# Row sums interleaved with the first pass, expert mixing split in two, and a reordered final batch on the Vector engine

A Trainium2 kernel in raw Bass, reviewed for correctness before it was run.

## The reference

~~~python
import numpy as np
import jax
import jax.numpy as jnp
def _softmax(x, axis=-1):
    return jax.nn.softmax(x, axis=axis)
def _gelu(x):
    return jax.nn.gelu(x, approximate=True)
def _silu(x):
    return jax.nn.silu(x)
def _sigmoid(x):
    return jax.nn.sigmoid(x)
def _layernorm(x, axis=-1, eps=1e-05):
    m = jnp.mean(x, axis=axis, keepdims=True)
    v = jnp.var(x, axis=axis, keepdims=True)
    return (x - m) / jnp.sqrt(v + eps)
def _scatter_add(tgt, idx, src, axis=0):
    return tgt.at[idx].add(src)
def _segment_sum(src, seg, n):
    return jax.ops.segment_sum(src, seg, n)
kernel_name = 'mk_adaln_ffn_d1_seqx_r2_a88f7d'
def setup_inputs(seed: int=0):
    np.random.seed(seed)
    _w = jnp.asarray
    def _rec_inputs():
        import jax
        import jax.numpy as jnp
        _rk = jax.random.key(seed)
        x = -0.000125 + 0.9999 * jax.random.normal(jax.random.fold_in(_rk, 1), (32, 128, 2048), jnp.float32)
        _lenS = 128 - jax.random.randint(jax.random.fold_in(_rk, 7), (32,), 0, max(1, 128 // 4) + 1, jnp.int32)
        _lenS2 = 128 - jax.random.randint(jax.random.fold_in(_rk, 8), (32,), 0, max(1, 128 // 4) + 1, jnp.int32)
        cond_128 = 0.0061147 + 1.02565 * jax.random.normal(jax.random.fold_in(_rk, 11), (32, 128), jnp.float32)
        return (x, cond_128)
    x, cond_128 = _rec_inputs()
    def _L0_cond_setup():
        import jax, jax.numpy as jnp
        import numpy as np
        K = 8
        T = 1.0
        D_EMBD = 128
        IN_C = 128
        OUT_C = 128
        BS = 32
        H = 2048
        HID = 128
        key = jax.random.key(seed)
        ks = jax.random.split(key, 10)
        s = lambda fan_in: 1.0 / np.sqrt(fan_in)
        return {'x': jax.random.normal(ks[0], (BS, IN_C, H), dtype=jnp.float32), 'embedding': jax.random.normal(ks[1], (BS, D_EMBD), dtype=jnp.float32), 'W0': jax.random.normal(ks[2], (D_EMBD, HID), dtype=jnp.float32) * s(D_EMBD), 'b0': jnp.zeros((HID,), dtype=jnp.float32), 'W1': jax.random.normal(ks[3], (HID, HID), dtype=jnp.float32) * s(HID), 'b1': jnp.zeros((HID,), dtype=jnp.float32), 'W2': jax.random.normal(ks[4], (HID, K), dtype=jnp.float32) * s(HID), 'b2': jnp.zeros((K,), dtype=jnp.float32), 'weight': jax.random.normal(ks[5], (K, OUT_C, IN_C, 1), dtype=jnp.float32) * s(IN_C), 'bias_k': jax.random.normal(ks[6], (K, OUT_C), dtype=jnp.float32) * 0.1}
    _L0_cond_all = _L0_cond_setup()
    _L0_cond_in = {k: v for k, v in _L0_cond_all.items() if k in ('W0', 'b0', 'W1', 'b1', 'W2', 'b2', 'weight', 'bias_k')}
    del _L0_cond_all
    def _L0_ffn_setup():
        import jax, jax.numpy as jnp
        import numpy as np
        IN_F = 2048
        OUT_F = 2048
        N_CLUSTERS = 64
        THRESHOLD = 0.01
        TEMPERATURE = 0.1
        BATCH, SEQ = (4, 1024)
        key = jax.random.key(seed)
        k1, k2, k3, k4, k5 = jax.random.split(key, 5)
        s = 1.0 / np.sqrt(IN_F)
        return {'input': jax.random.normal(k1, (BATCH, SEQ, IN_F), dtype=jnp.float32), 'weight': jax.random.normal(k2, (OUT_F, IN_F), dtype=jnp.float32) * s, 'bias': jax.random.uniform(k3, (OUT_F,), dtype=jnp.float32, minval=-s, maxval=s), 'centroids': jax.random.normal(k4, (N_CLUSTERS, IN_F), dtype=jnp.float32) * s, 'assignments': jax.random.randint(k5, (OUT_F,), 0, N_CLUSTERS, dtype=jnp.int32)}
    _L0_ffn_all = _L0_ffn_setup()
    _L0_ffn_in = {k: v for k, v in _L0_ffn_all.items() if k in ('weight', 'bias', 'centroids', 'assignments')}
    del _L0_ffn_all
    return {'x': x, 'cond_128': cond_128, 'L0_cond_W0': _L0_cond_in['W0'], 'L0_cond_b0': _L0_cond_in['b0'], 'L0_cond_W1': _L0_cond_in['W1'], 'L0_cond_b1': _L0_cond_in['b1'], 'L0_cond_W2': _L0_cond_in['W2'], 'L0_cond_b2': _L0_cond_in['b2'], 'L0_cond_weight': _L0_cond_in['weight'], 'L0_cond_bias_k': _L0_cond_in['bias_k'], 'L0_ffn_weight': _L0_ffn_in['weight'], 'L0_ffn_bias': _L0_ffn_in['bias'], 'L0_ffn_centroids': _L0_ffn_in['centroids'], 'L0_ffn_assignments': _L0_ffn_in['assignments']}
def reference(x, cond_128, L0_cond_W0, L0_cond_b0, L0_cond_W1, L0_cond_b1, L0_cond_W2, L0_cond_b2, L0_cond_weight, L0_cond_bias_k, L0_ffn_weight, L0_ffn_bias, L0_ffn_centroids, L0_ffn_assignments):
    import jax
    import jax.numpy as jnp
    def _L0_cond_ref(x, embedding, W0, b0, W1, b1, W2, b2, weight, bias_k):
        import jax, jax.numpy as jnp
        import numpy as np
        K = 8
        T = 1.0
        D_EMBD = 128
        IN_C = 128
        OUT_C = 128
        BS = 32
        H = 2048
        HID = 128
        h = jax.nn.gelu(embedding @ W0 + b0, approximate=False)
        h = jax.nn.gelu(h @ W1 + b1, approximate=False)
        att = jax.nn.softmax((h @ W2 + b2) / T, axis=-1)
        agg_w = jnp.einsum('bk,koi->boi', att, weight[..., 0])
        agg_b = att @ bias_k
        out = jnp.einsum('boi,bih->boh', agg_w, x) + agg_b[:, :, None]
        return out
    def _L0_ffn_ref(input, weight, bias, centroids, assignments):
        import jax, jax.numpy as jnp
        import numpy as np
        IN_F = 2048
        OUT_F = 2048
        N_CLUSTERS = 64
        THRESHOLD = 0.01
        TEMPERATURE = 0.1
        BATCH, SEQ = (4, 1024)
        shape = input.shape
        x = input.reshape(-1, shape[-1])
        dots = jax.nn.softmax(x @ centroids.T / TEMPERATURE, axis=-1)
        hits = dots > THRESHOLD
        query_sel = jnp.any(hits, axis=1)
        cluster_sel = jnp.any(hits, axis=0)
        row_sel = cluster_sel[assignments]
        dense = x @ weight.T + bias
        out = jnp.where(query_sel[:, None] & row_sel[None, :], dense, jnp.zeros((), dense.dtype))
        return out.reshape(*shape[:-1], -1)
    x = x + _L0_ffn_ref(_L0_cond_ref(x, cond_128, L0_cond_W0, L0_cond_b0, L0_cond_W1, L0_cond_b1, L0_cond_W2, L0_cond_b2, L0_cond_weight, L0_cond_bias_k), L0_ffn_weight, L0_ffn_bias, L0_ffn_centroids, L0_ffn_assignments)
    return x
_drawn_inputs = setup_inputs
def setup_inputs(seed=0):
    import zlib
    import numpy as np
    out = dict(_drawn_inputs(seed))
    spreads = {'L0_cond_b0': (0.0, 0.516), 'L0_cond_b1': (0.0, 0.322), 'L0_cond_b2': (0.0, 0.292)}
    factors = {'L0_ffn_bias': 4.744}
    for name, (base, spread) in spreads.items():
        noise = np.random.default_rng([zlib.crc32(name.encode()), seed]).standard_normal(out[name].shape)
        drawn = base * np.exp(spread * noise) if base else spread * noise
        out[name] = jnp.asarray(drawn.astype(out[name].dtype))
    for name, factor in factors.items():
        out[name] = (out[name] * factor).astype(out[name].dtype)
    return out
~~~

## The kernel before

This version passed the check below.

Parts that the change does not touch are left out, as marked.

~~~python
from contextlib import ExitStack
import numpy as np
import concourse.bass as bass
from concourse import mybir
ALU = mybir.AluOpType
ACT = mybir.ActivationFunctionType
F32 = mybir.dt.float32
F32R = mybir.dt.float32r
BF16 = mybir.dt.bfloat16
I32 = mybir.dt.int32
U8 = mybir.dt.uint8
AX_X = mybir.AxisListType.X
P = 128
BANK = 512
GROUP = 4
THRESHOLD = 0.01
INV_TEMPERATURE = 10.0
def adaln_ffn_kernel(nc, x, xT, w_first, w_second, small_in, wk_T, ffn_bias, assignments, out):
    B, _, H = x.shape
    KT = H // P
    HALF = H // 2
    NC = w_first.shape[2] - HALF
    WIDE = HALF + NC
    NG = KT // GROUP
    K = wk_T.shape[2]
    WSLOTS = 4
    SUMMED = [t for t in range(KT) if t % 8 in (0, 2, 3, 5, 7)]
    TAIL = [(0, BANK), (BANK, BANK + 256), (BANK + 256, HALF)]
    CHUNKS = [[(0, 384), (384, 768), (768, WIDE)], [(0, BANK), (BANK, HALF)]]
    DOTS_AT = CHUNKS[0][2][1] - CHUNKS[0][2][0]
    assert DOTS_AT + NC <= BANK and KT % GROUP == 0 and B % 2 == 0
    with ExitStack() as ctx:
        def sb(name, shape, dt):
            return ctx.enter_context(nc.sbuf_tensor(name, shape, dt))
        def sem(name):
            return ctx.enter_context(nc.semaphore(name))
# ... lines 37 to 77 left out
        b0_sb, b1_sb, b2_sb, bkT = cut["b0"], cut["b1"], cut["b2"][0:1, :], cut["bias_k_T"]
        h1 = early[:, 384:384 + B]
        h2 = early[:, 416:416 + B]
        ident = early[0:B, 448:448 + B]
        att_max = early[0:B, 480:481]
        att_neg = early[0:B, 481:482]
        att_sum = early[0:B, 482:483]
        att_inv = early[0:B, 483:484]
        att_exp = early[0:B, 484:484 + K]
        att = early[0:B, 492:492 + K]
        att_diag = early[0:B, 512:512 + B * K]
        agg_b_term = early[:, 768:768 + B * K]
        assign_bc = first_half[:, 1, :].bitcast(I32)
        z_ps = [ctx.enter_context(nc.psum_tensor(f"z_ps{i}", [P, 3, BANK], F32)) for i in range(2)]
        d_ps = ctx.enter_context(nc.psum_tensor("d_ps", [P, 2, BANK], F32))
        h1_ps, h2_ps = d_ps[:, 0, 0:32], d_ps[:, 0, 32:64]
        logit_ps = d_ps[0:B, 0, 64:64 + K]
        att_ps = d_ps[:, 1, 0:B * K]
        dram_half = nc.dram_tensor("dense_first_half", [B, P, HALF], F32, kind="Internal").ap()
        x_start_in = [sem(f"x_start_in{g}") for g in range(KT // GROUP)]
        x_raw_in = sem("x_raw_in")
        w_raw_in = [sem(f"w_raw_in{i}") for i in range(WSLOTS)]
        small_done = sem("small_done")
        bias_in = sem("bias_in")
        wk_in = sem("wk_in")
        assign_in = sem("assign_in")
        half_out = [sem(f"half_out{i}") for i in range(2)]
        rest_in = [sem(f"rest_in{i}") for i in range(2)]
        out_done = [sem(f"out_done{i}") for i in range(2)]
        ones_ready = sem("ones_ready")
        zero_ready = sem("zero_ready")
        ident_ready = sem("ident_ready")
        cluster_id_ready = sem("cluster_id_ready")
# ... lines 111 to 152 left out
        hits_merged = sem("hits_merged")
        any_hit_doubled = sem("any_hit_doubled")
        counts_made = sem("counts_made")
        sel_ready = sem("sel_ready")
        mask_made = sem("mask_made")
        mask_ready = sem("mask_ready")
        offset_ready = sem("offset_ready")
        half_ready = sem("half_ready")
        masked_ready = sem("masked_ready")
        half_masked = sem("half_masked")
        out_ready = sem("out_ready")
        tail_z = sem("tail_z")
        tail_hi = sem("tail_hi")
        tail_lo = sem("tail_lo")
        tail_dense = sem("tail_dense")
        tail_offset = sem("tail_offset")
        tail_masked_offset = sem("tail_masked_offset")
        tail_scale = sem("tail_scale")
        tail_half_masked = sem("tail_half_masked")
        tail_half_ready = sem("tail_half_ready")
        tail_base = sem("tail_base")
        tail_scaled = sem("tail_scaled")
        tail_ready = sem("tail_ready")
        tail_out = sem("tail_out")
        def slot(t, width):
            return stage[:, (t % WSLOTS) * WIDE:(t % WSLOTS) * WIDE + width]
        def rest(par):
            return stage[:, par * H:(par + 1) * H]
        def width_of(t):
            return WIDE if t < KT else HALF
        def xg(t, g):
# ... lines 184 to 188 left out
        def _(sp):
            def load_x(b, s):
                sp.wait_ge(x_lo_ready, NG * s)
                sp.dma_start(x_raw[:, :, :], xT[b, :, :, :]).then_inc(x_raw_in, 16)
            def load_w(t):
                if t >= WSLOTS and t != KT:
                    sp.wait_ge(w_lo_ready, t - WSLOTS + 1)
                if WSLOTS <= t < KT and t - WSLOTS in SUMMED:
                    sp.wait_ge(w_summed, SUMMED.index(t - WSLOTS) + 1)
                src = w_first[t, :, :] if t < KT else w_second[t - KT, :, :]
                sp.dma_start(slot(t, width_of(t)), src).then_inc(w_raw_in[t % WSLOTS], 16)
            def load_for_sum(n):
                sp.wait_ge(w_summed, n + len(SUMMED))
                sp.dma_start(slot(0, HALF), w_second[n, :, :]).then_inc(sum_raw_in, 16)
            def store_half(b, par):
                sp.wait_ge(half_ready, b + 1)
                sp.dma_start(dram_half[b, :, :], first_half[:, par, :]).then_inc(half_out[par], 16)
            def load_rest(b, par):
                sp.dma_start(rest(par), x[b, :, :]).then_inc(rest_in[par], 16)
                sp.dma_start(first_half[:, par, :], dram_half[b, :, :]).then_inc(rest_in[par], 16)
            def store_out(b, par):
                sp.wait_ge(out_ready, b + 1)
                sp.dma_start(out[b, :, :], rest(par)).then_inc(out_done[par], 16)
            for t in range(KT):
                if t % GROUP == 0:
                    g = t // GROUP
                    sp.dma_start(xg(x_raw, g), xg(xT[0], g)).then_inc(x_start_in[g], 16)
                load_w(t)
                if t == 0:
                    sp.dma_start(packed, small_in).then_inc(small_done, 16)
            sp.dma_start(wk[:, :, :], wk_T).then_inc(wk_in, 16)
            load_x(1, 1)
            sp.dma_start(bias_bc[:, :], ffn_bias[0:HALF].partition_broadcast(P)).then_inc(bias_in, 16)
            for g in range(2):
                sp.dma_start(assign_bc[g * NC:(g + 1) * NC, :],
                             assignments[g * HALF:(g + 1) * HALF].partition_broadcast(NC)).then_inc(assign_in, 16)
            sp.wait_ge(w_lo_ready, KT)
            def step_first(b, par):
# ... lines 227 to 232 left out
            with sp.Fori(0, B // 2 - 2) as pair:
# ... lines 234 to 236 left out
                step_first(b + 1, 0)
            sp.wait_ge(w_summed, len(SUMMED) + KT)
            for t in range(KT, KT + GROUP):
                load_w(t)
# ... lines 241 to 248 left out
            sp.wait_ge(offset_ready, B)
            sp.dma_start(bias_bc[:, :], ffn_bias[HALF:H].partition_broadcast(P)).then_inc(bias_in, 16)
            sp.wait_ge(w_lo_ready, 2 * KT)
            for par in range(2):
                sp.wait_ge(half_out[par], turn(B - 2 + par, par))
            load_rest(0, 0)
            def step_second(b, par):
                load_x(b + 1, B + b + 1)
                if not isinstance(b, int) or b >= 2:
# ... lines 258 to 269 left out
            sp.wait_ge(tail_half_ready, 1)
            sp.dma_start(out[B - 1, :, 0:HALF], rest(1)[:, 0:HALF]).then_inc(tail_out, 16)
            for c, (a, e) in enumerate(TAIL):
                sp.wait_ge(tail_ready, c + 1)
                sp.dma_start(out[B - 1, :, HALF + a:HALF + e], rest(1)[:, HALF + a:HALF + e]).then_inc(tail_out, 16)
            sp.wait_ge(out_done[0], turn(B - 2, 0))
            sp.wait_ge(out_done[1], turn(B - 3, 1))
            sp.wait_ge(tail_out, 16 * (1 + len(TAIL)))
        @block.gpsimd
        def _(pool):
            nc.gpsimd.memset(ones, 1.0).then_inc(ones_ready, 1)
            nc.gpsimd.memset(ident, 0.0).then_inc(zero_ready, 1)
            pool.wait_ge(zero_ready, 1)
# ... lines 283 to 299 left out
            def add_tile(n):
                pool.wait_ge(w_summed, n + len(SUMMED))
                pool.wait_ge(sum_raw_in, 16 * n + 16)
                nc.gpsimd.tensor_tensor(w_sum[:, 0:HALF], w_sum[:, 0:HALF], slot(0, HALF), ALU.add).then_inc(w_summed, 1)
            pool.wait_ge(rowsum_made, 1)
            pool.wait_ge(sum_raw_in, 16)
            nc.gpsimd.tensor_copy(w_sum[:, 0:HALF], slot(0, HALF)).then_inc(w_summed, 1)
            add_tile(1)
            with pool.Fori(0, B // 2 - 2) as pair:
                add_tile(pair + 2)
        @block.scalar
        def _(act):
            def split_w(t):
                width = width_of(t)
                act.wait_ge(w_raw_in[t % WSLOTS], 16 * (t // WSLOTS + 1))
                if t >= KT and t % GROUP == 0:
                    act.wait_ge(tiles_used, NG * (B - 1) + (t - KT) // GROUP + 1)
                nc.scalar.copy(w_hi[:, t % KT, 0:width], slot(t, width)).then_inc(w_hi_ready, 1)
            def split_x(s, g):
                act.wait_ge(x_raw_in, 16 * s)
                act.wait_ge(tiles_used, NG * s - NG + g + 1)
                nc.scalar.copy(xg(x_hi, g), xg(x_raw, g)).then_inc(x_hi_ready, 1)
            def split_z(s, par, phase, wait_before=True):
                act.wait_ge(tiles_used, NG * s + NG)
                if wait_before:
                    act.wait_ge(dense_ready, s)
                if phase == 0:
                    nc.scalar.copy(z_hi[:, 0:768].rearrange("p (a n) -> p a n", a=2), z_ps[par][:, 0:2, 0:384])
                    nc.scalar.copy(z_hi[:, 768:WIDE], z_ps[par][:, 2, 0:WIDE - 768]).then_inc(z_hi_ready, 1)
                else:
                    nc.scalar.copy(z_hi[:, 0:HALF].rearrange("p (a n) -> p a n", a=2),
                                   z_ps[par][:, 0:2, :]).then_inc(z_hi_ready, 1)
            def exp_scores(s):
                act.wait_ge(neg_max_ready, s + 1)
                nc.scalar.activation(probs[:, :], scores[:, :], ACT.Exp, bias=neg_max[:, :],
                                     scale=INV_TEMPERATURE, accum_out=exp_sum[:, :]).then_inc(probs_ready, 1)
            for t in range(KT):
                if t % GROUP == 0:
                    act.wait_ge(x_start_in[t // GROUP], 16)
                    nc.scalar.copy(xg(x_hi, t // GROUP), xg(x_raw, t // GROUP)).then_inc(x_hi_ready, 1)
                split_w(t)
                if t == 2:
                    act.wait_ge(h1_made, 1)
                    act.wait_ge(small_done, 16)
                    nc.scalar.activation(h1, h1_ps, ACT.Gelu, bias=b0_sb).then_inc(h1_ready, 1)
                if t == 4:
                    act.wait_ge(h2_made, 1)
                    nc.scalar.activation(h2, h2_ps, ACT.Gelu, bias=b1_sb).then_inc(h2_ready, 1)
                if t == 8:
                    act.wait_ge(att_neg_ready, 1)
                    nc.scalar.activation(att_exp, logit_ps, ACT.Exp, bias=att_neg,
                                         accum_out=att_sum).then_inc(att_exp_ready, 1)
            for g in range(NG - 1):
                split_x(1, g)
            def step(b, s, par, phase, last=False):
                split_z(s - 1, 1 - par, phase)
                split_x(s, NG - 1)
# ... lines 357 to 393 left out
            for c, (a, e) in enumerate(TAIL):
                act.wait_ge(tail_z, c + 1)
                nc.scalar.copy(z_hi[:, a:e], z_ps[1][:, c, 0:e - a]).then_inc(tail_hi, 1)
        @block.vector
        def _(dve):
            def split_w(t):
                width = width_of(t)
                dve.wait_ge(w_hi_ready, t + 1)
                nc.vector.tensor_tensor(w_lo[:, t % KT, 0:width], slot(t, width),
                                        w_hi[:, t % KT, 0:width].bitcast(F32), ALU.subtract).then_inc(w_lo_ready, 1)
            def split_x(s, g):
                dve.wait_ge(x_hi_ready, NG * s + g + 1)
                nc.vector.tensor_tensor(xg(x_lo, g), xg(x_raw, g), xg(x_hi, g).bitcast(F32),
                                        ALU.subtract).then_inc(x_lo_ready, 1)
            def split_z(s, par, phase):
                dve.wait_ge(z_hi_ready, s + 1)
                if phase == 0:
                    nc.vector.tensor_tensor(z_lo[:, 0:768].rearrange("p (a n) -> p a n", a=2),
                                            z_ps[par][:, 0:2, 0:384],
                                            z_hi[:, 0:768].bitcast(F32).rearrange("p (a n) -> p a n", a=2),
                                            ALU.subtract)
                    nc.vector.tensor_tensor(z_lo[:, 768:WIDE], z_ps[par][:, 2, 0:WIDE - 768],
                                            z_hi[:, 768:WIDE].bitcast(F32), ALU.subtract).then_inc(z_lo_ready, 1)
                else:
                    nc.vector.tensor_tensor(z_lo[:, 0:HALF].rearrange("p (a n) -> p a n", a=2),
                                            z_ps[par][:, 0:2, :],
                                            z_hi[:, 0:HALF].bitcast(F32).rearrange("p (a n) -> p a n", a=2),
                                            ALU.subtract).then_inc(z_lo_ready, 1)
            def mix_weights(b, s, first=False, outs=None):
                if outs is not None:
                    dve.wait_ge(out_ready, outs)
                if not first:
                    dve.wait_ge(dense_ready, s)
                att_b = att_bc[:, bass.ds(b * K, K)].unsqueeze(1).broadcast_to([P, P, K])
                nc.vector.tensor_tensor(temp[:, :].rearrange("p (o k) -> p o k", k=K), wk[:, :, :], att_b,
                                        ALU.mult).then_inc(agg_terms, 1)
                dve.wait_ge(agg_terms, s + 1)
                nc.vector.tensor_reduce(agg_w[:, :], temp[:, :].rearrange("p (o k) -> p o k", k=K), AX_X,
                                        ALU.add).then_inc(agg_summed, 1)
                dve.wait_ge(agg_summed, s + 1)
                nc.vector.tensor_copy(agg_hi[:, :], agg_w[:, :]).then_inc(agg_hi_ready, 1)
                dve.wait_ge(agg_hi_ready, s + 1)
                nc.vector.tensor_tensor(agg_lo[:, :], agg_w[:, :], agg_hi[:, :].bitcast(F32),
                                        ALU.subtract).then_inc(agg_ready, 1)
            def start_softmax(b, par):
                dve.wait_ge(dots_ready, b + 1)
                nc.vector.scalar_tensor_tensor(out=scores[:, :], in0=rowsum[:, HALF:WIDE],
                                               scalar=agg_b[:, bass.ds(b, 1)],
                                               in1=z_ps[par][:, 2, DOTS_AT:DOTS_AT + NC],
                                               op0=ALU.mult, op1=ALU.add).then_inc(scores_ready, 1)
                dve.wait_ge(scores_ready, b + 1)
                nc.vector.tensor_reduce(row_max[:, :], scores[:, :], AX_X, ALU.max).then_inc(row_max_ready, 1)
                dve.wait_ge(row_max_ready, b + 1)
                nc.vector.tensor_scalar(neg_max[:, :], row_max[:, :], -INV_TEMPERATURE, None,
                                        ALU.mult).then_inc(neg_max_ready, 1)
            def find_hits(b):
                dve.wait_ge(probs_ready, b + 1)
                nc.vector.reciprocal(exp_inv[:, :], exp_sum[:, :]).then_inc(exp_inv_ready, 1)
                dve.wait_ge(exp_inv_ready, b + 1)
                nc.vector.tensor_scalar(probs[:, :], probs[:, :], exp_inv[:, 0:1], THRESHOLD,
                                        ALU.mult, ALU.is_gt).then_inc(hit_ready, 1)
                dve.wait_ge(hit_ready, b + 1)
                nc.vector.tensor_reduce(query_sel[:, bass.ds(b, 1)], probs[:, :], AX_X, ALU.max)
                nc.vector.tensor_tensor(any_hit[:, 0, :], any_hit[:, 0, :], probs[:, :],
                                        ALU.max).then_inc(hits_merged, 1)
            def make_offset(dst, b, s):
                nc.vector.scalar_tensor_tensor(out=dst, in0=rowsum[:, 0:HALF], scalar=agg_b[:, bass.ds(b, 1)],
                                               in1=bias_bc[:, :], op0=ALU.mult, op1=ALU.add).then_inc(offset_ready, 1)
                dve.wait_ge(offset_ready, s + 1)
            def dense_of(dst, s, ready):
                dve.wait_ge(dense_ready, s + 1)
                nc.vector.tensor_tensor(dst, dst, d_ps[:, :, :].rearrange("p a n -> p (a n)"),
                                        ALU.add).then_inc(ready, 1)
            def finish_first(b, par):
                if not isinstance(b, int) or b >= 2:
                    dve.wait_ge(half_out[par], turn(b, par) - 16)
                make_offset(first_half[:, par, :], b, b)
                dense_of(first_half[:, par, :], b, half_ready)
            def finish_second(b, s, par):
                rows = rest(par)
                dense_of(temp[:, :], s, dense_drained)
                dve.wait_ge(dense_drained, b + 1)
                nc.vector.scalar_tensor_tensor(out=temp[:, :], in0=temp[:, :], scalar=query_sel[:, bass.ds(b, 1)],
                                               in1=row_mask[:, HALF:H], op0=ALU.mult,
                                               op1=ALU.mult).then_inc(masked_ready, 1)
                dve.wait_ge(rest_in[par], 2 * turn(b, par))
                nc.vector.scalar_tensor_tensor(out=first_half[:, par, :], in0=first_half[:, par, :],
                                               scalar=query_sel[:, bass.ds(b, 1)], in1=row_mask[:, 0:HALF],
                                               op0=ALU.mult, op1=ALU.mult).then_inc(half_masked, 1)
                dve.wait_ge(half_masked, b + 1)
                nc.vector.tensor_tensor(rows[:, 0:HALF], rows[:, 0:HALF], first_half[:, par, :], ALU.add)
                dve.wait_ge(masked_ready, b + 1)
                nc.vector.tensor_tensor(rows[:, HALF:H], rows[:, HALF:H], temp[:, :], ALU.add).then_inc(out_ready, 1)
            def copy_rowsum(phase):
                dve.wait_ge(rowsum_made, phase + 1)
                if phase == 0:
                    nc.vector.tensor_copy(rowsum[:, HALF:WIDE], z_ps[1][:, 2, 0:NC]).then_inc(cluster_sum_ready, 1)
                nc.vector.tensor_copy(rowsum[:, 0:HALF],
                                      d_ps[:, :, :].rearrange("p a n -> p (a n)")).then_inc(rowsum_ready, 1)
            nc.vector.memset(any_hit[:, :, :], 0.0).then_inc(any_hit_zeroed, 1)
            for t in range(KT):
# ... lines 495 to 497 left out
                if t == 7:
                    dve.wait_ge(logits_made, 1)
                    nc.vector.tensor_reduce(att_max, logit_ps, AX_X, ALU.max).then_inc(att_max_ready, 1)
                    dve.wait_ge(att_max_ready, 1)
                    nc.vector.tensor_scalar(att_neg, att_max, -1.0, None, ALU.mult).then_inc(att_neg_ready, 1)
                if t == 10:
                    dve.wait_ge(att_exp_ready, 1)
                    nc.vector.reciprocal(att_inv, att_sum).then_inc(att_inv_ready, 1)
                    dve.wait_ge(att_inv_ready, 1)
                    nc.vector.tensor_scalar(att, att_exp, att_inv, None, ALU.mult).then_inc(att_ready, 1)
                    dve.wait_ge(att_ready, 1)
                    dve.wait_ge(ident_ready, 1)
                    nc.vector.tensor_tensor(att_diag.rearrange("p (b k) -> p b k", k=K),
                                            ident.unsqueeze(2).broadcast_to([B, B, K]),
                                            att.unsqueeze(1).broadcast_to([B, B, K]),
                                            ALU.mult).then_inc(att_diag_ready, 1)
                if t == 13:
                    dve.wait_ge(att_spread, 1)
                    nc.vector.tensor_copy(att_bc[:, :], att_ps).then_inc(att_bc_ready, 1)
                    dve.wait_ge(att_bc_ready, 1)
                    terms = agg_b_term.rearrange("p (b k) -> p b k", k=K)
                    nc.vector.tensor_tensor(terms, att_bc[:, :].rearrange("p (b k) -> p b k", k=K),
                                            bkT.unsqueeze(1).broadcast_to([P, B, K]),
                                            ALU.mult).then_inc(agg_b_terms, 1)
                    dve.wait_ge(agg_b_terms, 1)
                    nc.vector.tensor_reduce(agg_b[:, :], terms, AX_X, ALU.add).then_inc(agg_b_ready, 1)
            dve.wait_ge(agg_b_ready, 1)
            dve.wait_ge(wk_in, 16)
            mix_weights(0, 0, first=True)
            split_x(1, 0)
            copy_rowsum(0)
            for g in range(1, NG - 1):
                split_x(1, g)
            dve.wait_ge(assign_in, 32)
            dve.wait_ge(cluster_id_ready, 2)
            nc.vector.tensor_scalar(onehot[:, :], assign_bc, cluster_id[:, 0:1], None,
                                    ALU.is_equal).then_inc(onehot_ready, 1)
            dve.wait_ge(onehot_ready, 1)
            dve.wait_ge(rowsum_ready, 1)
            dve.wait_ge(bias_in, 16)
            dve.wait_ge(any_hit_zeroed, 1)
            def step_first(b, par):
                split_z(b - 1, 1 - par, 0)
                split_x(b, NG - 1)
# ... lines 542 to 574 left out
            dve.wait_ge(hits_merged, B)
            nc.vector.tensor_copy(any_hit[:, 1, :], any_hit[:, 0, :]).then_inc(any_hit_doubled, 1)
            split_x(B + 1, 1)
            mix_weights(0, B)
            split_x(B + 1, 2)
            dve.wait_ge(counts_made, 1)
            nc.vector.tensor_scalar(sel_bc[:, :], z_ps[0][:, 2, 0:P], 0.5, None, ALU.is_gt).then_inc(sel_ready, 1)
            copy_rowsum(1)
            dve.wait_ge(rowsum_ready, 2)
            dve.wait_ge(bias_in, 32)
            def copy_mask(half):
                for c in range(2):
                    at = half * HALF + c * BANK
                    dve.wait_ge(mask_made, 2 * (1 - half) + c + 1)
                    nc.vector.tensor_copy(row_mask[:, at:at + BANK], z_ps[c][:, 2, :]).then_inc(mask_ready, 1)
            def step_second(b, par, last=False):
                s = b + B
                split_z(s - 1, 1 - par, 1)
                split_x(s, NG - 1)
                make_offset(temp[:, :], b - 1, s - 1)
                if not last:
                    split_x(s + 1, 0)
                if isinstance(b, int) and b == 1:
                    for half in (1, 0):
                        copy_mask(half)
                    dve.wait_ge(mask_ready, 4)
                finish_second(b - 1, s - 1, 1 - par)
                if not last:
                    split_x(s + 1, 1)
                mix_weights(b, s, outs=b)
                if not last:
                    split_x(s + 1, 2)
            step_second(1, 1)
            step_second(2, 0)
            with dve.Fori(0, B // 2 - 2) as pair:
                b = 2 * pair + 3
                step_second(b, 1)
                step_second(b + 1, 0)
            step_second(B - 1, 1, last=True)
            rows, scale = rest(1), first_half[:, 0, :]
            sel = query_sel[:, B - 1:B]
            dve.wait_ge(agg_ready, 2 * B)
            nc.vector.scalar_tensor_tensor(out=temp[:, :], in0=rowsum[:, 0:HALF], scalar=agg_b[:, B - 1:B],
                                           in1=bias_bc[:, :], op0=ALU.mult, op1=ALU.add).then_inc(tail_offset, 1)
            dve.wait_ge(out_ready, B - 1)
            nc.vector.tensor_scalar(scale, row_mask[:, HALF:H], sel, None, ALU.mult).then_inc(tail_scale, 1)
            dve.wait_ge(rest_in[1], 2 * turn(B - 1, 1))
            nc.vector.scalar_tensor_tensor(out=first_half[:, 1, :], in0=first_half[:, 1, :], scalar=sel,
                                           in1=row_mask[:, 0:HALF], op0=ALU.mult,
                                           op1=ALU.mult).then_inc(tail_half_masked, 1)
            dve.wait_ge(tail_offset, 1)
            dve.wait_ge(tail_scale, 1)
            nc.vector.tensor_tensor(temp[:, :], temp[:, :], scale, ALU.mult).then_inc(tail_masked_offset, 1)
            dve.wait_ge(tail_half_masked, 1)
            nc.vector.tensor_tensor(rows[:, 0:HALF], rows[:, 0:HALF], first_half[:, 1, :],
                                    ALU.add).then_inc(tail_half_ready, 1)
            dve.wait_ge(tail_masked_offset, 1)
            nc.vector.tensor_tensor(rows[:, HALF:H], rows[:, HALF:H], temp[:, :], ALU.add).then_inc(tail_base, 1)
            def tail_split(c):
                a, e = TAIL[c]
                dve.wait_ge(tail_hi, c + 1)
                nc.vector.tensor_tensor(z_lo[:, a:e], z_ps[1][:, c, 0:e - a], z_hi[:, a:e].bitcast(F32),
                                        ALU.subtract).then_inc(tail_lo, 1)
            def tail_finish(c):
                a, e = TAIL[c]
                dve.wait_ge(tail_dense, c + 1)
                nc.vector.tensor_tensor(temp[:, a:e], z_ps[0][:, c, 0:e - a], scale[:, a:e],
                                        ALU.mult).then_inc(tail_scaled, 1)
                dve.wait_ge(tail_scaled, c + 1)
                nc.vector.tensor_tensor(rows[:, HALF + a:HALF + e], rows[:, HALF + a:HALF + e], temp[:, a:e],
                                        ALU.add).then_inc(tail_ready, 1)
            tail_split(0)
            dve.wait_ge(tail_base, 1)
            tail_split(1)
            tail_finish(0)
            tail_split(2)
            tail_finish(1)
            tail_finish(2)
        @block.tensor
        def _(pe):
            def group(s, par, phase, g, w_tile=None, small=None):
                pe.wait_ge(x_lo_ready, NG * s + g + 1)
                if g == 0 and (not isinstance(s, int) or s >= 2):
                    pe.wait_ge(z_lo_ready, s - 1)
                    if phase == 0:
                        pe.wait_ge(scores_ready, s - 1)
                for k in range(g * GROUP, (g + 1) * GROUP):
                    if w_tile is not None:
                        pe.wait_ge(w_lo_ready, w_tile + k + 1)
# ... lines 664 to 668 left out
                    if small is not None and k == (g + 1) * GROUP - 1:
                        last.then_inc(tiles_used, 1)
                        small(k)
                    elif k == (g + 1) * GROUP - 1:
                        last.then_inc(tiles_used, 1)
                    elif small is not None:
                        small(k)
            def mixed(dst, a, e):
                for n, (wt, zt) in enumerate(((agg_hi, z_hi), (agg_hi, z_lo), (agg_lo, z_hi))):
                    last = nc.tensor.matmul(dst, wt[:, :], zt[:, a:e], start=(n == 0), stop=(n == 2))
                return last
            def mix(s, par, phase):
                pe.wait_ge(agg_ready, s + 1)
                pe.wait_ge(z_lo_ready, s + 1)
                if phase == 0:
                    mixed(z_ps[par][:, 2, DOTS_AT:DOTS_AT + NC], HALF, WIDE).then_inc(dots_ready, 1)
                for c in range(2):
                    last = mixed(d_ps[:, c, :], c * BANK, (c + 1) * BANK)
                last.then_inc(dense_ready, 1)
            def sum_rows(phase):
                parts = [(d_ps[:, 0, :], 0, BANK), (d_ps[:, 1, :], BANK, HALF)]
                if phase == 0:
                    parts.append((z_ps[1][:, 2, 0:NC], HALF, WIDE))
                    for t in range(KT):
                        if t not in SUMMED:
                            for wt in (w_hi, w_lo):
                                for dst, a, e in parts:
                                    nc.tensor.matmul(dst, ones_r[:, :], wt[:, t, a:e],
                                                     start=(t == 1 and wt is w_hi), stop=False)
                pe.wait_ge(w_summed, len(SUMMED) + KT * phase)
                for dst, a, e in parts:
                    last = nc.tensor.matmul(dst, ones, w_sum[:, a:e], start=(phase == 1), stop=True)
                last.then_inc(rowsum_made, 1)
            def small(k):
                if k == 0:
                    pe.wait_ge(small_done, 16)
                    nc.tensor.matmul(h1_ps, w0_sb, cond_sb, start=True, stop=True).then_inc(h1_made, 1)
                if k == 3:
                    pe.wait_ge(h1_ready, 1)
                    nc.tensor.matmul(h2_ps, w1_sb, h1, start=True, stop=True).then_inc(h2_made, 1)
                if k == 6:
                    pe.wait_ge(h2_ready, 1)
                    pe.wait_ge(ones_ready, 1)
                    nc.tensor.matmul(logit_ps, h2, w2_sb, start=True, stop=False)
                    nc.tensor.matmul(logit_ps, ones[0:1, 0:B], b2_sb, start=False, stop=True).then_inc(logits_made, 1)
                if k == 12:
                    pe.wait_ge(att_diag_ready, 1)
                    nc.tensor.matmul(att_ps, ones[0:B, :], att_diag, start=True, stop=True).then_inc(att_spread, 1)
            for g in range(NG):
                group(0, 0, 0, g, w_tile=0, small=small)
            pe.wait_ge(att_bc_ready, 1)
            sum_rows(0)
            def step_first(b, par):
                group(b, par, 0, 0)
                pe.wait_ge(rowsum_ready, 1)
                if not isinstance(b, int) or b >= 2:
                    pe.wait_ge(half_ready, b - 1)
                mix(b - 1, 1 - par, 0)
                for g in range(1, NG):
                    group(b, par, 0, g)
            pe.wait_ge(cluster_sum_ready, 1)
            step_first(1, 1)
            step_first(2, 0)
            with pe.Fori(0, B // 2 - 2) as pair:
                b = 2 * pair + 3
                step_first(b, 1)
                step_first(b + 1, 0)
# ... lines 736 to 743 left out
            nc.tensor.matmul(z_ps[0][:, 2, 0:P], any_hit[:, :, :].rearrange("p a n -> p (a n)"), ones,
                             start=True, stop=True).then_inc(counts_made, 1)
            pe.wait_ge(half_ready, B)
            sum_rows(1)
            def make_mask(half):
                rows = slice(half * NC, (half + 1) * NC)
                for c in range(2):
                    if half == 0:
                        pe.wait_ge(mask_ready, c + 1)
                    nc.tensor.matmul(z_ps[c][:, 2, :], sel_bc[rows, :], onehot[rows, c * BANK:(c + 1) * BANK],
                                     start=True, stop=True).then_inc(mask_made, 1)
            def step_second(b, par):
                first = isinstance(b, int) and b == 1
                group(b + B, par, 1, 0)
# ... lines 758 to 774 left out
            def tail_mix(c):
                a, e = TAIL[c]
                pe.wait_ge(tail_lo, c + 1)
                pe.wait_ge(agg_ready, 2 * B)
                pe.wait_ge(z_lo_ready, 2 * B - 1)
                mixed(z_ps[0][:, c, 0:e - a], a, e).then_inc(tail_dense, 1)
            for c, (a, e) in enumerate(TAIL):
                if c == 0:
                    pe.wait_ge(z_lo_ready, 2 * B - 2)
                    pe.wait_ge(mask_ready, 4)
                for k in range(KT):
                    if c == 0 and k % GROUP == 0:
                        pe.wait_ge(x_lo_ready, NG * (2 * B - 1) + k // GROUP + 1)
                    for xt, wt in ((x_hi, w_hi), (x_hi, w_lo), (x_lo, w_hi)):
                        last = nc.tensor.matmul(z_ps[1][:, c, 0:e - a], xt[:, k, :], wt[:, k, a:e],
                                                start=(k == 0 and xt is x_hi and wt is w_hi),
                                                stop=(k == KT - 1 and xt is x_lo))
                    if c == 0 and k == KT // 2:
                        pe.wait_ge(dense_drained, B - 2)
                        mix(2 * B - 2, 0, 1)
                last.then_inc(tail_z, 1)
                if c >= 1:
                    tail_mix(c - 1)
# ... lines 798 to 800 left out
def kernel(**inputs):
# ... lines 802 to 804 left out
    B, T, H = x.shape
# ... lines 806 to 808 left out
    K = inputs["L0_cond_W2"].shape[1]
# ... lines 810 to 838 left out
    for name, a in arrays.items():
        feed[f"in_{name}"] = np.ascontiguousarray(a)
        a = feed[f"in_{name}"]
        args.append(nc.dram_tensor(f"in_{name}", a.shape, mybir.dt.from_np(a.dtype), kind="ExternalInput").ap())
    args.append(nc.dram_tensor("out", x.shape, F32, kind="ExternalOutput").ap())
# ... lines 844 to 847 left out
~~~

## The change

The change shortens three serial stretches. The row-sum matmuls move into the first batch's tile loop, so the small conditioning matmuls give up `d_ps` and use banks 0 and 1 of `z_ps[1]`. Weight mixing is split into `sum_experts`, which can run early because it scratches in the dead `w_sum`, and `split_agg`, which alone waits for the matmuls that read the previous weights. The last batch is written out by hand so that its mask, offset and half-row work fill waits on the tensor engine, with the finished `x_raw` as scratch.

~~~diff
--- before.py
+++ after.py
@@ -89,11 +89,11 @@
         agg_b_term = early[:, 768:768 + B * K]
         assign_bc = first_half[:, 1, :].bitcast(I32)
         z_ps = [ctx.enter_context(nc.psum_tensor(f"z_ps{i}", [P, 3, BANK], F32)) for i in range(2)]
         d_ps = ctx.enter_context(nc.psum_tensor("d_ps", [P, 2, BANK], F32))
-        h1_ps, h2_ps = d_ps[:, 0, 0:32], d_ps[:, 0, 32:64]
-        logit_ps = d_ps[0:B, 0, 64:64 + K]
-        att_ps = d_ps[:, 1, 0:B * K]
+        h1_ps, h2_ps = z_ps[1][:, 0, 0:B], z_ps[1][:, 0, B:2 * B]
+        logit_ps = z_ps[1][0:B, 0, 2 * B:2 * B + K]
+        att_ps = z_ps[1][:, 1, 0:B * K]
         dram_half = nc.dram_tensor("dense_first_half", [B, P, HALF], F32, kind="Internal").ap()
         x_start_in = [sem(f"x_start_in{g}") for g in range(KT // GROUP)]
         x_raw_in = sem("x_raw_in")
         w_raw_in = [sem(f"w_raw_in{i}") for i in range(WSLOTS)]
@@ -164,9 +164,8 @@
         tail_z = sem("tail_z")
         tail_hi = sem("tail_hi")
         tail_lo = sem("tail_lo")
         tail_dense = sem("tail_dense")
-        tail_offset = sem("tail_offset")
         tail_masked_offset = sem("tail_masked_offset")
         tail_scale = sem("tail_scale")
         tail_half_masked = sem("tail_half_masked")
         tail_half_ready = sem("tail_half_ready")
@@ -418,24 +417,27 @@
                     nc.vector.tensor_tensor(z_lo[:, 0:HALF].rearrange("p (a n) -> p a n", a=2),
                                             z_ps[par][:, 0:2, :],
                                             z_hi[:, 0:HALF].bitcast(F32).rearrange("p (a n) -> p a n", a=2),
                                             ALU.subtract).then_inc(z_lo_ready, 1)
-            def mix_weights(b, s, first=False, outs=None):
-                if outs is not None:
-                    dve.wait_ge(out_ready, outs)
-                if not first:
+            def sum_experts(b, s, scratch):
+                terms = scratch[:, 0:P * K].rearrange("p (o k) -> p o k", k=K)
+                att_b = att_bc[:, bass.ds(b * K, K)].unsqueeze(1).broadcast_to([P, P, K])
+                nc.vector.tensor_tensor(terms, wk[:, :, :], att_b, ALU.mult).then_inc(agg_terms, 1)
+                dve.wait_ge(agg_terms, s + 1)
+                if not isinstance(s, int) or s > 0:
+                    dve.wait_ge(agg_ready, s)
+                nc.vector.tensor_reduce(agg_w[:, :], terms, AX_X, ALU.add).then_inc(agg_summed, 1)
+            def split_agg(s):
+                dve.wait_ge(agg_summed, s + 1)
+                if not isinstance(s, int) or s > 0:
                     dve.wait_ge(dense_ready, s)
-                att_b = att_bc[:, bass.ds(b * K, K)].unsqueeze(1).broadcast_to([P, P, K])
-                nc.vector.tensor_tensor(temp[:, :].rearrange("p (o k) -> p o k", k=K), wk[:, :, :], att_b,
-                                        ALU.mult).then_inc(agg_terms, 1)
-                dve.wait_ge(agg_terms, s + 1)
-                nc.vector.tensor_reduce(agg_w[:, :], temp[:, :].rearrange("p (o k) -> p o k", k=K), AX_X,
-                                        ALU.add).then_inc(agg_summed, 1)
-                dve.wait_ge(agg_summed, s + 1)
                 nc.vector.tensor_copy(agg_hi[:, :], agg_w[:, :]).then_inc(agg_hi_ready, 1)
                 dve.wait_ge(agg_hi_ready, s + 1)
                 nc.vector.tensor_tensor(agg_lo[:, :], agg_w[:, :], agg_hi[:, :].bitcast(F32),
                                         ALU.subtract).then_inc(agg_ready, 1)
+            def mix_weights(b, s):
+                sum_experts(b, s, temp)
+                split_agg(s)
             def start_softmax(b, par):
                 dve.wait_ge(dots_ready, b + 1)
                 nc.vector.scalar_tensor_tensor(out=scores[:, :], in0=rowsum[:, HALF:WIDE],
                                                scalar=agg_b[:, bass.ds(b, 1)],
@@ -522,9 +524,9 @@
                     dve.wait_ge(agg_b_terms, 1)
                     nc.vector.tensor_reduce(agg_b[:, :], terms, AX_X, ALU.add).then_inc(agg_b_ready, 1)
             dve.wait_ge(agg_b_ready, 1)
             dve.wait_ge(wk_in, 16)
-            mix_weights(0, 0, first=True)
+            mix_weights(0, 0)
             split_x(1, 0)
             copy_rowsum(0)
             for g in range(1, NG - 1):
                 split_x(1, g)
@@ -586,51 +588,49 @@
                 for c in range(2):
                     at = half * HALF + c * BANK
                     dve.wait_ge(mask_made, 2 * (1 - half) + c + 1)
                     nc.vector.tensor_copy(row_mask[:, at:at + BANK], z_ps[c][:, 2, :]).then_inc(mask_ready, 1)
-            def step_second(b, par, last=False):
+            def step_second(b, par):
                 s = b + B
                 split_z(s - 1, 1 - par, 1)
                 split_x(s, NG - 1)
+                if not isinstance(b, int) or b >= 2:
+                    dve.wait_ge(out_ready, b - 1)
                 make_offset(temp[:, :], b - 1, s - 1)
-                if not last:
-                    split_x(s + 1, 0)
+                sum_experts(b, s, w_sum)
+                split_x(s + 1, 0)
                 if isinstance(b, int) and b == 1:
                     for half in (1, 0):
                         copy_mask(half)
                     dve.wait_ge(mask_ready, 4)
                 finish_second(b - 1, s - 1, 1 - par)
-                if not last:
-                    split_x(s + 1, 1)
-                mix_weights(b, s, outs=b)
-                if not last:
-                    split_x(s + 1, 2)
+                split_agg(s)
+                split_x(s + 1, 1)
+                split_x(s + 1, 2)
             step_second(1, 1)
             step_second(2, 0)
             with dve.Fori(0, B // 2 - 2) as pair:
                 b = 2 * pair + 3
                 step_second(b, 1)
                 step_second(b + 1, 0)
-            step_second(B - 1, 1, last=True)
-            rows, scale = rest(1), first_half[:, 0, :]
+            split_z(2 * B - 2, 0, 1)
+            split_x(2 * B - 1, NG - 1)
+            dve.wait_ge(out_ready, B - 2)
+            make_offset(temp[:, :], B - 2, 2 * B - 2)
+            sum_experts(B - 1, 2 * B - 1, w_sum)
+            rows = rest(1)
+            spare = x_raw[:, :, :].rearrange("p k i -> p (k i)")
+            scale, base = spare[:, 0:HALF], spare[:, HALF:H]
             sel = query_sel[:, B - 1:B]
-            dve.wait_ge(agg_ready, 2 * B)
-            nc.vector.scalar_tensor_tensor(out=temp[:, :], in0=rowsum[:, 0:HALF], scalar=agg_b[:, B - 1:B],
-                                           in1=bias_bc[:, :], op0=ALU.mult, op1=ALU.add).then_inc(tail_offset, 1)
-            dve.wait_ge(out_ready, B - 1)
-            nc.vector.tensor_scalar(scale, row_mask[:, HALF:H], sel, None, ALU.mult).then_inc(tail_scale, 1)
             dve.wait_ge(rest_in[1], 2 * turn(B - 1, 1))
             nc.vector.scalar_tensor_tensor(out=first_half[:, 1, :], in0=first_half[:, 1, :], scalar=sel,
                                            in1=row_mask[:, 0:HALF], op0=ALU.mult,
                                            op1=ALU.mult).then_inc(tail_half_masked, 1)
-            dve.wait_ge(tail_offset, 1)
-            dve.wait_ge(tail_scale, 1)
-            nc.vector.tensor_tensor(temp[:, :], temp[:, :], scale, ALU.mult).then_inc(tail_masked_offset, 1)
             dve.wait_ge(tail_half_masked, 1)
             nc.vector.tensor_tensor(rows[:, 0:HALF], rows[:, 0:HALF], first_half[:, 1, :],
                                     ALU.add).then_inc(tail_half_ready, 1)
-            dve.wait_ge(tail_masked_offset, 1)
-            nc.vector.tensor_tensor(rows[:, HALF:H], rows[:, HALF:H], temp[:, :], ALU.add).then_inc(tail_base, 1)
+            finish_second(B - 2, 2 * B - 2, 0)
+            split_agg(2 * B - 1)
             def tail_split(c):
                 a, e = TAIL[c]
                 dve.wait_ge(tail_hi, c + 1)
                 nc.vector.tensor_tensor(z_lo[:, a:e], z_ps[1][:, c, 0:e - a], z_hi[:, a:e].bitcast(F32),
@@ -643,10 +643,18 @@
                 dve.wait_ge(tail_scaled, c + 1)
                 nc.vector.tensor_tensor(rows[:, HALF + a:HALF + e], rows[:, HALF + a:HALF + e], temp[:, a:e],
                                         ALU.add).then_inc(tail_ready, 1)
             tail_split(0)
+            dve.wait_ge(x_lo_ready, NG * 2 * B)
+            nc.vector.tensor_scalar(scale, row_mask[:, HALF:H], sel, None, ALU.mult).then_inc(tail_scale, 1)
+            tail_split(1)
+            make_offset(base, B - 1, 2 * B - 1)
+            dve.wait_ge(tail_scale, 1)
+            nc.vector.tensor_tensor(base, base, scale, ALU.mult).then_inc(tail_masked_offset, 1)
+            dve.wait_ge(tail_masked_offset, 1)
+            nc.vector.tensor_tensor(rows[:, HALF:H], rows[:, HALF:H], base, ALU.add).then_inc(tail_base, 1)
+            dve.wait_ge(out_ready, B - 1)
             dve.wait_ge(tail_base, 1)
-            tail_split(1)
             tail_finish(0)
             tail_split(2)
             tail_finish(1)
             tail_finish(2)
@@ -684,20 +692,16 @@
                     mixed(z_ps[par][:, 2, DOTS_AT:DOTS_AT + NC], HALF, WIDE).then_inc(dots_ready, 1)
                 for c in range(2):
                     last = mixed(d_ps[:, c, :], c * BANK, (c + 1) * BANK)
                 last.then_inc(dense_ready, 1)
+            row_sums = [(d_ps[:, 0, :], 0, BANK), (d_ps[:, 1, :], BANK, HALF), (z_ps[1][:, 2, 0:NC], HALF, WIDE)]
+            def sum_tile(t):
+                for wt in (w_hi, w_lo):
+                    for dst, a, e in row_sums:
+                        nc.tensor.matmul(dst, ones_r[:, :], wt[:, t, a:e], start=(t == 1 and wt is w_hi), stop=False)
             def sum_rows(phase):
-                parts = [(d_ps[:, 0, :], 0, BANK), (d_ps[:, 1, :], BANK, HALF)]
-                if phase == 0:
-                    parts.append((z_ps[1][:, 2, 0:NC], HALF, WIDE))
-                    for t in range(KT):
-                        if t not in SUMMED:
-                            for wt in (w_hi, w_lo):
-                                for dst, a, e in parts:
-                                    nc.tensor.matmul(dst, ones_r[:, :], wt[:, t, a:e],
-                                                     start=(t == 1 and wt is w_hi), stop=False)
                 pe.wait_ge(w_summed, len(SUMMED) + KT * phase)
-                for dst, a, e in parts:
+                for dst, a, e in row_sums[0:3 - phase]:
                     last = nc.tensor.matmul(dst, ones, w_sum[:, a:e], start=(phase == 1), stop=True)
                 last.then_inc(rowsum_made, 1)
             def small(k):
                 if k == 0:
@@ -707,18 +711,21 @@
                     pe.wait_ge(h1_ready, 1)
                     nc.tensor.matmul(h2_ps, w1_sb, h1, start=True, stop=True).then_inc(h2_made, 1)
                 if k == 6:
                     pe.wait_ge(h2_ready, 1)
-                    pe.wait_ge(ones_ready, 1)
                     nc.tensor.matmul(logit_ps, h2, w2_sb, start=True, stop=False)
                     nc.tensor.matmul(logit_ps, ones[0:1, 0:B], b2_sb, start=False, stop=True).then_inc(logits_made, 1)
                 if k == 12:
                     pe.wait_ge(att_diag_ready, 1)
                     nc.tensor.matmul(att_ps, ones[0:B, :], att_diag, start=True, stop=True).then_inc(att_spread, 1)
+                if k not in SUMMED:
+                    if k == 1:
+                        pe.wait_ge(ones_ready, 1)
+                    sum_tile(k)
             for g in range(NG):
                 group(0, 0, 0, g, w_tile=0, small=small)
+            sum_rows(0)
             pe.wait_ge(att_bc_ready, 1)
-            sum_rows(0)
             def step_first(b, par):
                 group(b, par, 0, 0)
                 pe.wait_ge(rowsum_ready, 1)
                 if not isinstance(b, int) or b >= 2:
~~~

## The check

The check is the build for the chip, then a run in the instruction-level simulator with its race detector on. The run must end, and the outputs must be finite and agree with the reference within bounds. The ways it can end:

A. it passes
B. a data race: two accesses to the same memory (SBUF, PSUM or DRAM) that nothing orders, a PSUM bank conflict among them
C. a semaphore race: a wait that different increments can meet, or an increment or clear that is not ordered with a wait and can change what the wait sees
D. deadlock or hang: instructions wait on each other for ever, whether the build finds the cycle, the simulator stops, or the run times out
E. NaN or inf turns up in an output or on the way
F. wrong values: finite, but they differ from the reference by more than the check allows
G. a read of memory that was never written or still holds another tile's data, or an access out of bounds
H. the build refuses the kernel: no space, an operand or instruction that the hardware rules do not allow, or a check of the builder such as low-precision accumulation
I. the chip stops the program with an error

## The review, before the run

**PSUM in the first pass.** `sum_tile` keeps groups open in both `d_ps` banks and in `z_ps[1][:, 2, 0:NC]` from k=1 until `sum_rows(0)`.
- The small matmuls now start groups only in banks 0 and 1 of `z_ps[1]`, and the main accumulation uses `z_ps[0]`. No `start=True` clears an open group's bits.
- The first tile outside `SUMMED` is t=1, which matches `start=(t == 1 and wt is w_hi)`. The last matmul has start False and stop True.
- The `h1_ps` and `h2_ps` reads end before the next write to that bank (`h1_ready`, `h2_ready`).
- The `logit_ps` reads end before `att_diag_ready`. The `att_ps` read ends before `pe.wait_ge(att_bc_ready, 1)`, and `cluster_sum_ready` guards bank 2. All of these precede batch 1's first write to `z_ps[1]`.
- While DVE or ACT reads banks 0 and 1, PE writes other banks.

**Operands of `sum_tile`.** `w_lo_ready >= k + 1` covers both split halves. The `ones_ready` wait now sits at k=1, ahead of the logit matmul that also needs it. `ones_r` is declared out of sight. `memset(ones, ...)` takes a bare AP and no other readiness semaphore is visible, so the two appear to be views of one buffer.

**Scratch of `sum_experts`.**
- `P*K` is 1024, so it fits `temp` and `w_sum`.
- Rewriting the scratch is safe because `split_agg(s-1)` already waited `agg_summed >= s`.
- `agg_w` is rewritten only after `agg_ready >= s`.
- `agg_hi` and `agg_lo` are rewritten only after `dense_ready >= s`, when mix s-1 has finished.
- `w_sum` is last read by `sum_rows(1)`. DVE passes `rowsum_made >= 2` in `copy_rowsum(1)` before `step_second(1, 1)`, and Pool's adds precede that through `w_summed`.

**`temp` in the second phase.** `dve.wait_ge(out_ready, b - 1)` is reached after `finish_second(b-2)`, the last reader. At b=1 the earlier user is `mix_weights(0, B)`, closed by `agg_summed`. The tail waits for B-2 = 30 before the offset and for B-1 = 31 before `tail_finish` writes `temp`.

**Counts.**
- The loop ends at b=30; the tail covers s=63.
- `offset_ready`: 32 + 31 + 1 = 64, matching the wait for 2B in `make_offset(base, B - 1, 2 * B - 1)`.
- `x_lo_ready`: 64 × 4 = 256 = `NG * 2 * B`.
- `agg_ready` reaches 64 for `tail_mix`; `dense_ready` reaches 63 before `split_agg(63)`.

**`x_raw` as scratch.** All 256 `x_lo_ready` increments mean that the last load and both readers of `x_raw` are done. PE reads only `x_hi` and `x_lo`. `scale` and `base` are disjoint, and `tail_scale`, `offset_ready`, `tail_masked_offset` and `tail_base` order the chain.

**Progress.** PE's `mix(2B-2)` needs `agg_ready` 63 and `dense_drained` 30, both from `step_second(30)`, and `z_lo_ready` 63, the tail's first operation. `tail_mix(0)` needs `split_agg(63)` and `tail_split(0)`; neither waits on it.

**Least trusted place.** The tail waits `rest_in[1]` for batch 31 before `finish_second(B - 2, ...)` raises `out_ready` to 31. If SP stored batch 30 before loading rest 31, both engines would hang. The SP lines are left out. However, `load_rest(0, 0)` stands before `step_second`, whose guarded branch directly follows `load_x`. That fits a wait on `out_done`, then load b, then store b-1. The gap's 12 lines fit that shape exactly, with the tail also loading before storing. Load 31 then needs only store 29, which needs `out_ready` 30, already given.

**A second hidden point.** `w_sum` must not share bytes with `row_mask`. A rough SBUF sum with a one-byte mask and a separate `w_sum` comes to about 223 KiB of 224, so no alias is forced.

**Numerics.** The row-sum order is unchanged, and the tail does the same products and sums.

Chances: A 0.86, B 0.04, C 0.01, D 0.04, E 0.005, F 0.02, G 0.01, H 0.01, I 0.005.

Forecast: A

## The result

The version passed the check.

## Which parts matter

Each of these was run through the same check:

- the change without its part at lines 631 to 648 (from `dve.wait_ge(tail_masked_offset, 1)`) of the kernel before: deadlocked ("DeadlockException: Deadlock detected! / simulate(): machine quiescent with 8 timeline(s) still parked — deadlock: /   core 0 I-1394: parked on SemWait { wait: SyncWait { sync_type: semaphore, id: 180, ant_name: Some("tail_masked_offset"), wait_mode: sem_ge_imm, wait_value: Some(1), wait_reg: None }, receive_overhead_ns: 7 }")

## Why

The version passed. The main places where it could have failed are closed as follows.

**Row sums inside the first pass.** `sum_tile` opens groups in both `d_ps` banks and in bank 2 of `z_ps[1]` at k=1. It adds to them at k=4, 6, 9, 12 and 14, the tiles outside `SUMMED`. The conditioning matmuls at k=3, 6 and 12 use `start=True`. The Trainium skill's page "PSUM — Partial Sum Buffer" states that such a start clears the written bits of the whole bank on the quadrants it touches.

Left in `d_ps`, the k=3 start would have lost tile 1's sum in bank 0: `h2_ps` replaces it in its own columns, and tile 4 overwrites it in the others, where the bits are clear. The new `h1_ps`, `h2_ps`, `logit_ps` and `att_ps` sit in banks 0 and 1 of `z_ps[1]`, where no group is open. That layout also keeps the ScalarE and VectorE reads of them off the banks PE is summing into. The slip was not run.

**Reuse of those banks.** `pe.wait_ge(att_bc_ready, 1)` still stands before `step_first(1, 1)`, and `pe.wait_ge(cluster_sum_ready, 1)` guards bank 2. Moving `sum_rows(0)` ahead of the first wait is harmless, since it writes only banks 0 and 1 of `d_ps` and bank 2 of `z_ps[1]`.

**Splitting the mixing.** `sum_experts` overwrites `agg_w`, so it waits `agg_ready >= s`. `split_agg` overwrites what PE reads, so it keeps `dve.wait_ge(dense_ready, s)`. From `step_second(1, 1)` on, the scratch is `w_sum`, whose last reader until then is `sum_rows(1)`. `copy_rowsum(1)` waits `rowsum_made >= 2` before `step_second(1, 1)`. In the first phase Pool is still adding into `w_sum`, and there `mix_weights` keeps `temp`.

**The moved wait on `temp`.** In `step_second` the wait is now `dve.wait_ge(out_ready, b - 1)` and stands before `finish_second(b - 1, ...)`. By then only batches 0 to b-2 have been finished, which makes b-1 increments. Keeping the old value b at the new place would make VectorE wait for an increment that it issues later itself. That was not run.

**The tail.** `scale` leaves `first_half[:, 0, :]`, which `finish_second(B - 2, 2 * B - 2, 0)` uses, and goes to `x_raw`. `dve.wait_ge(x_lo_ready, NG * 2 * B)` waits for 256, all 64 × 4 increments. `tail_finish` does not rewrite `temp` until `dve.wait_ge(out_ready, B - 1)` has passed. `split_agg(2 * B - 1)` and `tail_split(0)` precede every wait that depends on `tail_mix(0)`.

**What the left-out run shows.** Without the part from line 631 the program deadlocks on `tail_masked_offset` at value 1. In code order, the old wait at line 631 then remains. The old producer ahead of it, `nc.vector.tensor_tensor(temp[:, :], temp[:, :], scale, ALU.mult)`, is removed by another part of the change. The new producer, after `tail_split(0)`, belongs to the part left out. No instruction raises the semaphore, so the waiter has no holder. The run shows that removing the old tail and adding the new one belong together. It does not test bank placement, scratch reuse or the moved waits.

**What stays open.** The VectorE order puts `rest_in[1]` for the last batch before the `out_ready` increment of batch B-2. Since the run ended, SP cannot hold that load behind a store that needs `out_ready` 31. The SP lines themselves are left out. Likewise the correct output speaks against a harmful alias of `w_sum`, but its declaration is not printed. No run removes a single wait.

## On a chip

By the Trainium skill's page "ScalarE: Activation LUTs", the chip's exp is a table fit measured up to 165 ULP off on inputs in [1, 2), while the code cuts the softmax at `THRESHOLD` with `ALU.is_gt`. A probability very near 0.01 could therefore switch a query or a cluster's rows on a chip. No chip run is shown, and nothing shown says how the simulator evaluates exp.

## The review in hindsight

The forecast of A was right. The steps that decided it were the bank account ("No `start=True` clears an open group's bits"), the semaphore counts (64 for `offset_ready`, 256 for `x_lo_ready`), and the progress argument that neither `split_agg(63)` nor `tail_split(0)` waits on `tail_mix(0)`.

The least trusted place was well chosen: the tail's `rest_in[1]` wait before the last `out_ready` increment could have hung if SP ordered its store first. The SP lines are left out. The review inferred their order from the neighbouring lines, and the completed run agrees.

One step is weak. The remark that a rough sum of "about 223 KiB of 224" means "no alias is forced" shows at most that separate buffers could fit if none of the 224 KiB is set aside for DMA descriptors, not that they are separate. The passing output, rather than that estimate, supports the conclusion.

## What to carry to other kernels

When a reordering replaces a hand-written tail, list every semaphore wait that remains and find its increment ahead of it. The run with half of the tail swapped parked for ever on a wait whose producer had gone. When accumulation is interleaved with other matmuls, give the others banks in which no group is open, because by the PSUM page of the Trainium skill a start clears the written bits of the whole bank on the quadrants it writes.
